# A change to a kernel

A Trainium2 kernel in raw Bass. Each change is traced through the code before it is run; then its result is given, and at the end why.

## The inputs

From the reference program:

~~~python
kernel_name = 'mk_decoder_postln_d1_seqx_r4_0fdf3f'
~~~

The reference program's inputs, by name, type and shape:

~~~text
x: float32 [8, 512, 256]
ctx_512: float32 [8, 1024, 128]
L0_attn_W_qkv: float32 [256, 3072]
L0_attn_RF: float32 [16, 64, 64]
L0_attn_W_out: float32 [1024, 256]
L0_attn_b_out: float32 [256]
L0_xattn_Wk: float32 [256, 256]
L0_xattn_bk: float32 [256]
L0_xattn_Wq: float32 [256, 256]
L0_xattn_bq: float32 [256]
L0_xattn_Wv: float32 [256, 256]
L0_xattn_bv: float32 [256]
L0_xattn_Wck: float32 [128, 256]
L0_xattn_bck: float32 [256]
L0_xattn_Wcq: float32 [256, 256]
L0_xattn_bcq: float32 [256]
L0_xattn_Wcv: float32 [128, 256]
L0_xattn_bcv: float32 [256]
L0_xattn_Wp: float32 [256, 256]
L0_xattn_bp: float32 [256]
L0_ffn_gate_w: float32 [8, 256]
L0_ffn_gate_b: float32 [8]
L0_ffn_w1: float32 [8, 1024, 256]
L0_ffn_b1: float32 [8, 1024]
L0_ffn_w2: float32 [8, 256, 1024]
L0_ffn_b2: float32 [8, 256]
~~~

## The kernel

This version passes the check below. Parts that the changes do not touch are left out, as marked.

~~~python
import numpy as np
import concourse.bass as bass
from concourse import mybir
from contextlib import ExitStack
F32 = mybir.dt.float32
F32R = mybir.dt.float32r
BF16 = mybir.dt.bfloat16
I32 = mybir.dt.int32
U32 = mybir.dt.uint32
ALU = mybir.AluOpType
ACT = mybir.ActivationFunctionType
AX = mybir.AxisListType
P = 128
B, T, C = 8, 512, 256
NT = T // P
KC = C // P
LH, LD = 16, 64
LR = LH * LD
NPAIR = LH // 2
QUAD = 32
NQ = P // QUAD
XH, XD = 16, 16
TC_, CC = 1024, 128
NTC = TC_ // P
E, HID = 8, 1024
# ... lines 26 to 28 left out
SCALE = float(1.0 / np.sqrt(XD))
NEG = -1e30
LOWEST = -3.0e38
HROW = 4 * XD
MROW = HROW // NT
ZW = 32
# ... lines 35 to 51 left out
JN = {name: n for n, (name, _, _, _) in enumerate(JOBS)}
WHO = {name: who for name, who, _, _ in JOBS}
SLOT = {name: slot for name, _, slot, _ in JOBS}
FORMER = {name: former for name, _, _, former in JOBS}
HALF = {"x1a": 0, "x1b": 1, "qc1": 0, "q1": 1, "proj0": 0, "proj1": 1}
ACT_AT = {name: sum(who in "AB" for _, who, _, _ in JOBS[:n + 1]) for name, n in JN.items()}
DVE_AT = {name: sum(who in "DB" for _, who, _, _ in JOBS[:n + 1]) for name, n in JN.items()}
N_ACT, N_DVE = ACT_AT["kf3"], DVE_AT["kf3"]
STAGED = {"kc0": (0, 0, ("qc1", "q1")), "kc1": (1, 0, ("q0", "k1")), "qc0": (0, 0, ("kc0",)), "q0": (1, 0, ("kc1",)),
# ... lines 61 to 63 left out
ST = {n: 16 * (2 if n[0] == "q" else 1) for n in STAGED}
HB = 2
PAIRS = XH // HB
SLOTS = 5
EARLY = 2
BANK = 512
NEARC, NEAR = 4 * 16, 8 * 16
CROSS_AT = {p: sum(16 if q == 0 else 32 for q in range(p % SLOTS, p + 1, SLOTS)) for p in range(PAIRS)}
SELF_AT = {p: sum(0 if q == 0 else 32 for q in range(p % SLOTS, p + 1, SLOTS)) for p in range(PAIRS)}
CROSS = [max(CROSS_AT[p] for p in range(i, PAIRS, SLOTS)) for i in range(SLOTS)]
SELF = [max(SELF_AT[p] for p in range(i, PAIRS, SLOTS)) for i in range(SLOTS)]
MAX_SELF = [[(3, 0)], [(2, 0), (0, 384)], [(1, 0)]]
EXP_SELF = [[(0, 0)], [(1, 0), (3, 384)], [(2, 0)]]
NSELF = len(EXP_SELF)
NU = NSELF + NTC
E_COLS = [512, 512, 256] + [BANK] * NTC
NMU = 2 * NT + len(MAX_SELF)
MBANKS = 3
# ... lines 82 to 88 stand in the diff
def head_half(j, a):
    half = a ^ SWAP[j % 4 // 2]
    return slice(half * LD, (half + 1) * LD)
FIRST_PARTS = [("v", 1, 3), ("qc1", 0, 3), ("q1", 0, 3), ("k1", 0, 3),
# ... lines 93 to 139 stand in the diff
def reciprocals_later():
    order = [e for e in ORDER if e[0] in ("max", "turn")]
    for p in range(PAIRS - 1):
        at = order.index(("turn", p, 0))
        order.insert(min(at + 1 + LATER, order.index(("turn", p + 1, 0))), order[at])
        del order[at]
    return order
DVE_ORDER = reciprocals_later()
RING = [e for e in ORDER if e[0] in ("max", "row", "turn")]
RING_AT = {e: n for n, e in enumerate(RING)}
NRING, NRED = len(RING), sum(e[0] == "max" for e in RING) + 1
# ... lines 151 to 161 stand in the diff
BLANKS = 3
GROUP = 512 // TILE
assert NTILE * TILE >= B * T + E * (TILE - 1) - (TILE - 1)
def decoder(nc, x, xT, ctxT, wqkT, wv_l, rf, w_out, b_out, wk, bk, wq, bq, wv, bv, wck, bck, wcq, bcq,
            wcv, bcv, wp, bp, gate_wT, gate_b, w1T, b1p, w2T, b2, ident_d, mask_qk, mask_kq, sel_d, fold_d,
            tri_d, iota_d, number_d, out, nb=B):
    xs = nc.dram_tensor("xs", [NTILE, TILE, CR], F32, kind="Internal").ap()
    ctx = ExitStack()
    with ctx:
        ident = ctx.enter_context(nc.sbuf_tensor("ident", [P, P], F32))
        eid = ctx.enter_context(nc.sbuf_tensor("eid", [P, NTILE], I32))
        s_moved = ctx.enter_context(nc.semaphore("s_moved"))
        s_w2 = ctx.enter_context(nc.semaphore("s_w2"))
        s_w = [ctx.enter_context(nc.semaphore(f"s_w{i}")) for i in range(2)]
        b1s = [ctx.enter_context(nc.sbuf_tensor(f"b1s{i}", [P, NHC], F32)) for i in range(2)]
        with nc.sbuf_tensor("w2s", [P, E * NHC * C], F32) as w2s, \
                nc.sbuf_tensor("w1s0", [P, KC, HID], F32) as w1s0, nc.sbuf_tensor("w1s1", [P, KC, HID], F32) as w1s1:
            pass
# ... lines 180 to 184 left out
def attentions(nc, x, xT, ctxT, wqkT, wv_l, rf, w_out, b_out, wk, bk, wq, bq, wv, bv, wck, bck,
               wcq, bcq, wcv, bcv, wp, bp, gate_wT, gate_b, w2T, ident_d, mask_qk, mask_kq, sel_d, fold_d,
               tri_d, iota_d, number_d, ident, eid, w2s, w1s, b1s, w1T, b1p, s_moved, s_w2, s_w, xs, nb):
    scr_k = {name: nc.dram_tensor(f"scr_{name}", [PAIRS, HB, XD, 2, w], F32, kind="Internal").ap()
             for name, w in (("k", T), ("kc", TC_))}
    scr_q = {name: nc.dram_tensor(f"scr_{name}", [PAIRS, HB, XD, 2, 2, T], F32, kind="Internal").ap()
             for name in ("q", "qc")}
    ctx = ExitStack()
    with ctx:
        def sb(name, shape, dt=F32):
            return ctx.enter_context(nc.sbuf_tensor(name, shape, dt))
# ... lines 196 to 202 left out
        zt = sb("zt", [P, 2 * NT * HB, VW])
        sb("spare", [P, (NT - 1) * P - 2 * NT * HB * VW])
# ... lines 205 to 213 left out
        hk.append(sb("hk4", [P, T + TC_], F32R))
# ... lines 215 to 217 left out
        es = sb("es", [P, ERING, HB * BANK])
# ... lines 219 to 264 left out
        hq.append(sb("hq4", [P, 2 * T], F32R))
        craw = [sb(f"craw{i}", [P, NT, HB, 3]) for i in range(2)]
        minus = sb("minus", [P, 2], F32R)
        minus_f = sb("minus_f", [P, 2])
        inblock = sb("inblock", [P, NT])
        zk = sb("zk", [P, 2, T // 2])
        rec = sb("rec", [P, 2 * NT * HB])
        yn = sb("yn", [P, 2 * NT * HB, XD])
        y_s = sb("y_s", [P, NT, C])
        psum01 = y_s[:].rearrange("p i c -> p (i c)")
        psum23 = r_s[:].rearrange("p i c -> p (i c)")
        yT_s = g_s[:, :, 0:T]
        lg = sb("lg", [P, NT, E])
        lmax = sb("lmax", [P, NT])
        lw = sb("lw", [P, NT, E])
        tri = sb("tri", [P, P], BF16)
        ones = sb("ones", [P, P], BF16)
        onehot = sb("onehot", [P, NT, E], BF16)
# ... lines 283 to 295 stand in the diff
        used = sb("used", [P, 1])
        anew = sb("anew", [P, E])
        apart = sb("apart", [P, E])
        where = sb("where", [P, NT, E])
        slotf = sb("slotf", [P, NT])
        slot = sb("slot", [P, NT], U32)
        begun = kvh[:].rearrange("p j r -> p (j r)")[:, 0:NTILE * E].rearrange("p (t e) -> p t e", e=E)
        owner = sb("owner", [P, NTILE])
        newer = sb("newer", [P, NTILE])
        known = sb("known", [P, NTILE])
        ps = [ctx.enter_context(nc.psum_tensor(f"ps{i}", [P, 2 * BANK], F32)) for i in range(4)]
        eslot = [ps[2], ps[3]]
        mbank = [ps[0][:, 0:BANK], ps[0][:, BANK:2 * BANK], ps[1][:, 0:BANK]]
        zbank = ps[1][:, BANK:2 * BANK]
        s_const = sem("s_const")
        s_wqk = [sem(f"s_wqk{n}") for n in range(4)]
        s_zrf = sem("s_zrf")
        s_rf = sem("s_rf")
# ... lines 314 to 340 left out
        s_exp = sem("s_exp")
        s_av = sem("s_av")
# ... lines 343 to 346 left out
        s_keep = sem("s_keep")
# ... lines 348 to 359 left out
        def cur(b, per, k):
            return b * per + (per + k)
# ... lines 362 to 367 left out
        NZ = NTILE * TILE // (P * BLANKS)
        assert NZ * P * BLANKS == NTILE * TILE
        @block.sync
        def _(sp):
# ... lines 372 to 393 left out
            const(iota[:], iota_d)
# ... lines 395 to 408 left out
            for n, src in enumerate((bk, bck, bq, bcq)):
                sp.dma_start(bias_c[:, n, :], src.rearrange("(k p) -> p k", p=P),
                             allow_slow_non_contiguous=True).then_inc(s_const, 16)
            for n, src in enumerate((bv, bcv)):
                sp.dma_start(bv_c[:, n, :], src.rearrange("(k p) -> p k", p=P),
                             allow_slow_non_contiguous=True).then_inc(s_const, 16)
            for dst, src in ((bo_bc, b_out), (bp_bc, bp), (gb_bc, gate_b)):
                const(dst[:], src.rearrange("(a c) -> a c", a=1).broadcast_to([P, dst.shape[1]]))
            sp.wait_ge(s_zsel, 1)
            for q in range(NQ):
                for dup in range(2):
                    for half in range(2):
                        row, head = q * QUAD + 4 * dup + 2 * half, 2 * (half * NQ + q)
                        sp.dma_start(sel_f[row:row + 2], sel_d[head:head + 2]).then_inc(s_sel, 16)
# ... lines 423 to 425 left out
            def near(name, done):
                stg, at, _ = STAGED[name]
                to = (hk if name[0] == "k" else hq)[0]
                col = T if name[:2] == "qc" else 0
                for n in range(2):
                    for dup in range(2):
                        row = 2 * n + dup if name[0] == "k" else 2 * dup + n
                        sp.dma_start(to[row:P:4, col:col + T].bitcast(F32), stage[0:HB * XD, stg, n, at:at + T].bitcast(F32)).then_inc(done, 16)
            def store(b, name, done=None):
                stg, at, _ = STAGED[name]
                if WHO[name] == "B":
                    sp.wait_ge(s_dve, cur(b, N_DVE, DVE_AT[name]))
                else:
                    sp.wait_ge(s_low, b * len(POOL_LOW) + (POOL_LOW.index(name) + 1))
# ... lines 440 to 443 left out
                if name[:-1] in scr_k:
                    to = scr_k[name[:-1]][half]
                    sp.dma_start(to.rearrange("p a r w t -> (p a r) w t"),
                                 stage[:, stg, :, at:at + to.shape[-1]].bitcast(F32)).then_inc(s_st[name], 16)
                else:
                    to = scr_q[name[:-1]][half]
                    for w in range(2):
                        sp.dma_start(to[:, :, :, w].rearrange("p a r d t -> (p a r) d t"),
                                     stage[:, stg, :, at:at + T].bitcast(F32)).then_inc(s_st[name], 16)
# ... lines 453 to 456 left out
            def free_slot(b, p):
                if p >= SLOTS:
                    sp.wait_ge(s_sc, cur(b, NEXP, (p - SLOTS + 1) * NU))
# ... lines 460 to 463 left out
            def load_keys(name, p, at, done):
                src = scr_k[name][p].rearrange("a r w t -> (a r w) t")
                rows, cols = src.shape
                sp.dma_start(hk[p % SLOTS][:, at:at + cols].bitcast(F32),
                             src.unsqueeze(1).broadcast_to([rows, 2, cols])).then_inc(done, 16)
            def load_queries(name, p, at, done):
                sp.dma_start(hq[p % SLOTS][:, at:at + T].bitcast(F32),
# ... lines 471 to 513 left out
            sp.wait_ge(s_av, NEXP * (nb + 1))
# ... lines 515 to 525 left out
        def _(pool):
            pool.sem_inc(s_xb, 2)
            pool.sem_inc(s_cut, PAIRS * NSELF)
            nc.gpsimd.iota(rowno[:], [[0, 1]], base=0, channel_multiplier=1).then_inc(s_rows, 1)
# ... lines 530 to 538 left out
            with pool.Fori(0, nb) as b:
# ... lines 540 to 551 left out
                for n, name in enumerate(POOL_LOW):
                    stg, at, _ = STAGED[name]
                    pool.wait_ge(s_act, cur(b, N_ACT, ACT_AT[name]))
                    nc.gpsimd.tensor_tensor(stage[:, stg, 1, at:at + T], whole[:, n, :],
                                            stage[:, stg, 0, at:at + T].bitcast(F32), ALU.subtract).then_inc(s_low, 1)
                def cut(p, n):
                    k = p * NU + n
                    pool.wait_ge(s_exp, cur(b, NEXP, k + 1))
                    pool.sem_inc(s_past, 1)
                    for j, col in EXP_SELF[n]:
                        block = es[:, k % ERING, :].rearrange("p (a c) -> p a c", a=HB)[:, :, col:col + P]
                        last = nc.gpsimd.affine_select(block, block, [[0, HB], [1, P]], ALU.is_ge, 0.0, base=0,
                                                       channel_multiplier=-1)
                    last.then_inc(s_cut, 1)
                def results(p):
                    pool.wait_ge(s_rec, b * (PAIRS - 1) + (p + 1))
                    pool.sem_inc(s_past, 1)
                    nc.gpsimd.tensor_tensor(yn[:], zt[:, :, 0:XD], rec[:].unsqueeze(2).broadcast_to([P, 2 * NT * HB, XD]),
                                            ALU.mult).then_inc(s_yn, 1)
                    pool.wait_ge(s_yn, b * (PAIRS - 1) + (p + 1))
                    pool.sem_inc(s_past, 1)
                    rows = sums_of()
                    nc.gpsimd.tensor_tensor(y_s[:, :, p * HB * XD:(p + 1) * HB * XD], rows[:, 0], rows[:, 1],
                                            ALU.add).then_inc(s_ys, 1)
                for kind, p, n in ORDER:
                    if kind == "exp" and n < NSELF:
                        cut(p, n)
                    elif kind == "turn" and p < PAIRS - 1:
# ... lines 580 to 584 left out
                for i in range(NT):
                    nc.gpsimd.indirect_dma_start(
                        xs_rows, bass.IndirectOffsetOnAxis(slot[:, i:i + 1], 0), x1[:, i, :], None,
                        bounds_check=NTILE * TILE - 1).then_inc(s_moved, 16)
# ... lines 589 to 591 left out
        def _(pe):
            mm, tr = nc.tensor.matmul, nc.tensor.transpose
            pe.sem_inc(s_ring, NRING)
            pe.sem_inc(s_sc, NEXP)
            pe.sem_inc(s_av, NEXP)
# ... lines 597 to 627 left out
            def ring_slot(b, entry):
                n = RING_AT[entry]
                if n >= MBANKS:
                    kind, p, _ = former = RING[n - MBANKS]
                    if kind == "row":
                        pe.wait_ge(s_mrow, cur(b, PAIRS, p + 1))
                    elif kind == "turn" and former != LAST_TURN:
# ... lines 635 to 638 left out
            def max_unit(b, p, m):
                n, a = divmod(m, HB)
# ... lines 641 to 650 left out
                pb, at = ring_slot(b, ("max", p, m)), slice(a * HROW, (a + 1) * HROW)
                if n >= 2 * NT:
                    for t, col in MAX_SELF[n - 2 * NT]:
                        w = (t + 1) * P
                        last = mm(pb[:, col:col + w], hq[i][at, t * P:(t + 1) * P], hk[i][at, 0:w], start=True, stop=True)
                else:
                    t, half = divmod(n, 2)
                    last = mm(pb, hq[i][at, T + t * P:T + (t + 1) * P],
                              hk[i][at, T + half * BANK:T + (half + 1) * BANK], start=True, stop=True)
                last.then_inc(s_ring, 1)
            def maxima_rows(b, p):
                pb = ring_slot(b, ("row", p, 0))
                pe.wait_ge(s_max, cur(b, PAIRS, p + 1))
                tr(pb[:, 0:P], mpad[:], ident[:]).then_inc(s_ring, 1)
            def exp_scores(b, p, n):
                i, k = p % SLOTS, p * NU + n
# ... lines 667 to 670 left out
                pe.wait_ge(s_exp, cur(b, NEXP, k - 1))
                pb = [eslot[k % 2][:, a * BANK:(a + 1) * BANK] for a in range(HB)]
                rows = [slice(a * HROW, (a + 1) * HROW) for a in range(HB)]
                w = int(n >= NSELF)
                neg = [minus[at, w:w + 1].broadcast_to([HROW, P]) for at in rows]
                turned = range(HB - 1, -1, -1)
                if n < NSELF:
                    for j, col in EXP_SELF[n]:
                        w = T - j * P
                        for a in turned:
                            mm(pb[a][:, col:col + w], hk[i][rows[a], j * P:(j + 1) * P], hq[i][rows[a], j * P:T],
                               start=True, stop=False)
                        for a in turned:
                            last = mm(pb[a][:, col:col + w], neg[a], mrow[p % 2][rows[a], j * P:T], start=False, stop=True)
                else:
                    j = n - NSELF
                    for a in turned:
                        mm(pb[a], hk[i][rows[a], T + j * P:T + (j + 1) * P], hq[i][rows[a], T:2 * T], start=True, stop=False)
                    for a in turned:
                        last = mm(pb[a], neg[a], mrow[p % 2][rows[a], :], start=False, stop=True)
                last.then_inc(s_sc, 1)
# ... lines 692 to 699 stand in the diff
                else:
                    pe.wait_ge(s_exp, cur(b, NEXP, p * NU + n + 1))
                z = zbank[:, 0:T // 2] if own else zbank[:, T // 2:T]
                for j, col in (EXP_SELF[n] if own else [(n - NSELF, 0)]):
                    first = j if own else 0
                    for f in range(2):
                        tiles = [t for t in (f, f + 2) if t >= first]
                        if not tiles:
                            continue
                        for a in range(HB):
                            at = a * BANK + col + (tiles[0] - first) * P
                            weights = e[:, at:at + P] if len(tiles) == 1 else \
                                e[:, a * BANK + col:a * BANK + col + T].rearrange("p (c f t) -> p c f t", c=2, f=2)[:, :, f, :] \
                                if first == 0 else e[:, at:at + 3 * P].rearrange("p (c t) -> p c t", c=3)[:, 0:3:2, :]
                            row = (f * HB + a) * ZW
                            last = mm(z[row:row + VW, (2 - len(tiles)) * P:2 * P], (va if own else vca)[:, j, p * HB + a, :], weights,
                                      start=n in (0, NSELF), stop=n in (NSELF - 1, NU - 1))
# ... lines 717 to 723 stand in the diff
                        last = tr(pb[:, col:col + P], zk[:, w, c * P:(c + 1) * P], ident[:])
                last.then_inc(s_ring, 1)
            def qfeat(i):
                def fill(t, halves=(0, 1)):
                    for a in halves:
                        j = 2 * i + a
                        for c in range(KC):
                            last = mm(t[:, a * T:(a + 1) * T], wqf[:, c, j * P:(j + 1) * P],
                                      xT_s[:, c, :], start=c == 0, stop=c == KC - 1)
                    return last
                return fill
            def kfeat(i):
                def fill(t, halves=(0, 1)):
                    for half in halves:
                        for c in range(KC):
                            last = mm(t[:, half * 512:(half + 1) * 512], xT_s[:, c, i * P:(i + 1) * P],
                                      wkf[:, c, half * 512:(half + 1) * 512], start=c == 0, stop=c == KC - 1)
                    return last
# ... lines 742 to 752 left out
            for c in range(KC):
                last = mm(ps[0][:, 0:C], bv_c[:, 0, c:c + 1].broadcast_to([P, P]), wp_s[:, c, :], start=c == 0, stop=c == KC - 1)
# ... lines 755 to 757 left out
            with pe.Fori(0, nb) as b:
# ... lines 759 to 792 left out
                def kvprod(t):
                    for j in range(NPAIR):
                        for c in range(KC):
                            for a in range(2):
                                at, own = head_half(j, a), slice(j * P + a * LD, j * P + (a + 1) * LD)
                                last = mm(t[at, j * LD:(j + 1) * LD], wvl[:, c, own], g_s[:, c, own],
# ... lines 799 to 807 left out
                def mprod(k):
                    def fill(t):
                        for first in range(2):
                            for s in range(2):
                                n = 2 * s + first
                                for a in range(2):
                                    at, j = head_half(4 * k + n, a), 4 * k + n
                                    last = mm(t[a * LD:(a + 1) * LD, n * C:(n + 1) * C], kvh[at, j, :], wo[at, j, :],
# ... lines 816 to 883 left out
                def rows(src, w, tiles=range(NT)):
                    def fill(t):
                        for n, i in enumerate(tiles):
# ... lines 887 to 902 left out
                for kind, p, n in ORDER:
                    if kind == "max":
                        max_unit(b, p, n)
                    elif kind == "row":
                        maxima_rows(b, p)
                    elif kind == "exp":
                        exp_scores(b, p, n)
                    elif kind == "weigh":
                        weigh(b, p, n)
                    elif kind == "turn":
                        turn_results(b, p)
                    elif p == "v":
                        part(b, p, n, values)
                    elif p in ("qc1", "q1", "k1"):
                        job(b, p, proj({"qc1": wcq_s, "q1": wq_s, "k1": wk_s}[p], 1))
                    elif p == "qf0" and n == 0:
                        pe.wait_ge(s_x, (b + 2) * 32)
                        part(b, p, n, qfeat(0))
                    elif kind == "part":
# ... lines 922 to 925 left out
                job(b, "proj0", rows(yT_s, wp_s, (0, 1)), act="yT")
                job(b, "proj1", rows(yT_s, wp_s, (2, 3)))
# ... lines 928 to 934 left out
                    for i in range(NT):
                        for c in range(KC):
                            last = mm(t[:, i * E:(i + 1) * E], x1T[:, c, i * P:(i + 1) * P], gw_s[:, c, :],
                                      start=c == 0, stop=c == KC - 1)
                    return last
                job(b, "gate", gate, act="x2T")
                part(b, "kf2", 1, kfeat(2))
                def rank(t):
                    mm(t[:, 0:NT * E], tri[:], onehot[:].rearrange("p i e -> p (i e)"), start=True, stop=False)
                    for i in range(NT - 1):
                        mm(t[:, (i + 1) * E:NT * E], ones[:], onehot[:, i].unsqueeze(1).broadcast_to([P, NT - 1 - i, E]),
                           start=False, stop=i == NT - 2)
                    for i in range(NT):
                        last = mm(t[:, NT * E:(NT + 1) * E], ones[:], onehot[:, i], start=i == 0, stop=i == NT - 1)
                    return last
                job(b, "rank", rank, dve="gate")
                job(b, "kf3", kfeat(3))
        @block.scalar
# ... lines 953 to 959 stand in the diff
            def relu_k(i, t):
                return nc.scalar.activation(phik[:, i, :], t[:], ACT.Relu)
            for n in range(2 * NQF):
                act.wait_ge(s_early, n + 1)
                (relu_q(n, ps[n]) if n < NQF else relu_k(n - NQF, ps[n - NQF])).then_inc(s_relu, 1)
            act.wait_ge(s_relu, 2 * NQF)
            act.sem_inc(s_act, N_ACT)
            with act.Fori(0, nb) as b:
                def full(name):
                    act.wait_ge(s_tile, cur(b, NJ, JN[name] + 1))
                    if name in HALF:
                        return ps[SLOT[name]][:, HALF[name] * BANK:(HALF[name] + 1) * BANK]
                    return ps[SLOT[name]]
                t = full("g0")
                nc.scalar.activation(g_s[:, 0, :], t[:], ACT.Copy).then_inc(s_act, 1)
                def high_part(name, bias_n, m, w, last=True):
                    stg, at, before = STAGED[name]
                    t = full(name)
                    for n in before:
                        act.wait_ge(s_st[n], cur(b, ST[n], 0 if n in LAST_STAGED else ST[n]))
                    high = nc.scalar.activation(stage[:, stg, 0, at:at + w], t[:, 0:w], ACT.Identity,
# ... lines 981 to 984 left out
                nc.scalar.activation(g_s[:, 1, :], t[:], ACT.Copy).then_inc(s_act, 1)
# ... lines 986 to 988 left out
                nc.scalar.activation(kvh[:], t[:, 0:NPAIR * LD].rearrange("p (j r) -> p j r", j=NPAIR),
                                     ACT.Copy).then_inc(s_act, 1)
                for k in range(2):
                    t = full(f"m{k}")
                    nc.scalar.activation(m_s[:, 4 * k:4 * k + 4, :], t[:].rearrange("p (a c) -> p a c", a=4),
                                         ACT.Copy).then_inc(s_act, 1)
                for k in range(2):
                    t = full(f"vc{k}")
                    nc.scalar.activation(vca[:, 4 * k:4 * k + 4, :, 0:XD], t[:].rearrange("p (a h d) -> p a h d", a=4, h=XH),
                                         ACT.Copy).then_inc(s_act, 1)
                high_part("kc1", 1, 1, TC_)
                nc.scalar.activation(x1T[:, 0, :], full("x1a"), ACT.Copy).then_inc(s_act, 1)
# ... lines 1001 to 1003 left out
                def whole_part(name, bias_n):
                    t = full(name)
                    high_part(name, bias_n, 1, T, last=False)
                    nc.scalar.activation(whole[:, POOL_LOW.index(name), :], t[:, 0:T], ACT.Identity,
                                         bias=bias_c[:, bias_n, 1:2]).then_inc(s_act, 1)
                def values():
                    nc.scalar.activation(va[:, :, :, 0:XD], full("v")[:].rearrange("p (i h d) -> p i h d", i=NT, h=XH),
                                         ACT.Copy).then_inc(s_act, 1)
                def maxima_rows(p):
                    n = RING_AT["row", p, 0]
                    act.wait_ge(s_ring, cur(b, NRING, n + 1))
                    if p >= 2:
                        act.wait_ge(s_sc, cur(b, NEXP, (p - 1) * NU))
                    for t in range(NT):
                        last = nc.scalar.activation(mrow[p % 2][:, t * P:(t + 1) * P], mbank[n % MBANKS][:, 0:P],
                                                    ACT.Copy, scale=inblock[:, t:t + 1])
                    last.then_inc(s_mrow, 1)
                def exp_unit(p, n):
                    w, k = E_COLS[n], p * NU + n
                    act.wait_ge(s_sc, cur(b, NEXP, k + 1))
                    act.wait_ge(s_av, cur(b, NEXP, k + 1 - ERING))
# ... lines 1025 to 1035 stand in the diff
                    act.wait_ge(s_ys, cur(b, PAIRS, p))
                    tv = mbank[s % MBANKS].rearrange("p (n d) -> p n d", d=ZW)
                    nc.scalar.activation(zt[:], tv[:, :, 0:VW], ACT.Copy).then_inc(s_zt, 1)
                for kind, p, n in ORDER:
                    if kind == "row":
                        maxima_rows(p)
                    elif kind == "turn" and p < PAIRS - 1:
                        turned(p)
# ... lines 1044 to 1050 stand in the diff
                        act.wait_ge(s_nearc, (b + 1) * NEARC)
                        whole_part("qc1", 3)
                    elif p == "q1":
                        act.wait_ge(s_near, (b + 1) * NEAR)
                        whole_part("q1", 2)
                    elif p == "k1":
                        whole_part("k1", 0)
                    elif kind == "part" and n == 1:
                        relu_q(int(p[-1]), full(p)).then_inc(s_act, 1)
                t = full("yT")
                nc.scalar.activation(yT_s, t[:].rearrange("p (c t) -> p c t", c=KC), ACT.Copy).then_inc(s_act, 1)
                relu_q(3, full("qf3")).then_inc(s_act, 1)
                for n in LAST_STAGED:
                    act.wait_ge(s_st[n], cur(b, ST[n], ST[n]))
                for i in range(2):
                    relu_k(i, full(f"kf{i}")).then_inc(s_act, 1)
                t = full("x2T")
                nc.scalar.activation(x1T[:], t[:].rearrange("p (c t) -> p c t", c=KC), ACT.Copy).then_inc(s_act, 1)
# ... lines 1069 to 1071 left out
        def _(dve):
            v = nc.vector
            steps = [0]
# ... lines 1075 to 1088 left out
            v.memset(place[:], 0.0)
            v.memset(room[:], 0.0)
            v.memset(used[:], 0.0)
            v.memset(owner[:], 0.0)
            for e in range(E):
                v.memset(rank8[:, e:e + 1], float(E - e))
            v.memset(zk[:], 0.0).then_inc(s_setup, 1)
            dve.wait_ge(s_setup, 1)
            for n in range(BLANKS):
                last = v.memset(blank[:, n * CR + C:(n + 1) * CR], NOBODY)
            last.then_inc(s_setup, 1)
            for n, w in enumerate((wqf, wkf)):
                for c in range(KC):
                    dve.wait_ge(s_wprod, 2 * n + c + 1)
                    last = v.tensor_copy(w[:, c, :], ps[2 * n + c][:])
            last.then_inc(s_setup, 1)
            dve.wait_ge(s_const, 16 * LOADS)
            v.tensor_copy(causal[:, (NT - 1) * P:NT * P], r_s[:, 0, 0:P])
# ... lines 1107 to 1113 stand in the diff
            v.reduce_sum(inblock[:], ident[:].rearrange("p (a t c) -> p t a c", a=HB, t=NT), AX.XY)
            v.tensor_tensor(bv_c[:, 0, :], bv_c[:, 0, :], bv_c[:, 1, :], ALU.add).then_inc(s_fold, 1)
            dve.wait_ge(s_sel, 16 * SEL_DMA)
            v.tensor_copy(sel[:], sel_f).then_inc(s_setup, 1)
            dve.wait_ge(s_rows, 1)
            v.tensor_scalar(rowin[:], rowno[:], QUAD - 1, None, ALU.bitwise_and).then_inc(s_rows, 1)
            dve.wait_ge(s_rows, 2)
            v.tensor_scalar(minus[:], minus_f[:], -1.0, None, ALU.mult)
            v.tensor_scalar(lowrow[:], rowin[:], 4.0, -1.0, ALU.is_ge, ALU.mult).then_inc(s_rows, 1)
            dve.wait_ge(s_rows, 3)
            dve.wait_ge(s_early, 2 * NQF + 1)
            v.tensor_tensor(bp_bc[:], ps[0][:, 0:C], bp_bc[:], ALU.add).then_inc(s_fold, 1)
            dve.wait_ge(s_fold, 2)
            dve.sem_inc(s_dve, N_DVE)
            def other_sums(psums):
                v.tensor_tensor(psum23, phik[:, 2, :], phik[:, 3, :], ALU.add).then_inc(s_psum, 1)
                dve.wait_ge(s_psum, psums)
                v.tensor_tensor(psum01, psum01, psum23, ALU.add).then_inc(s_psum, 1)
            dve.wait_ge(s_relu, 2 * NQF)
            other_sums(2)
            with dve.Fori(0, nb) as b:
                def step(ins):
                    steps[0] += 1
                    ins.then_inc(s_dstep, 1)
                    dve.wait_ge(s_dstep, b * NSTEP + steps[0])
# ... lines 1139 to 1155 left out
                v.scalar_tensor_tensor(rT[:], rhi[:].bitcast(F32), lowrow[:, 0:1], den[:], ALU.mult, ALU.add).then_inc(s_dve, 1)
                def low_part(name, bias_n, m, w):
                    stg, at, _ = STAGED[name]
                    t = full(name)
                    dve.wait_ge(s_act, cur(b, N_ACT, ACT_AT[name]))
                    for c in range(0, w, 512):
                        last = v.scalar_tensor_tensor(stage[:, stg, 1, at + c:at + c + 512], t[:, c:c + 512],
                                                      bias_c[:, bias_n, m:m + 1],
                                                      stage[:, stg, 0, at + c:at + c + 512].bitcast(F32), ALU.add, ALU.subtract)
                    last.then_inc(s_dve, 1)
                for k in range(4):
# ... lines 1167 to 1169 left out
                    v.tensor_tensor(phiq[:, 2 * k:2 * k + 2, :], phiq[:, 2 * k:2 * k + 2, :],
                                    t[:].rearrange("p (a t) -> p a t", a=2), ALU.mult).then_inc(s_dve, 1)
# ... lines 1172 to 1194 left out
                def reduce(p, m):
                    s = RING_AT["max", p, m]
                    n, a = divmod(m, HB)
# ... lines 1198 to 1205 left out
                    else:
                        t, half = divmod(n, 2)
                        last = v.reduce_max(craw[p % 2][:, t, a:a + 1, 1 + half], pb, AX.X)
                    last.then_inc(s_red, 1)
                    if m == MAXES - 1:
                        dve.wait_ge(s_red, cur(b, NRED, RED_AT["max", p, m]))
                        if p:
                            dve.wait_ge(s_ring, cur(b, NRING, RING_AT["row", p - 1, 0] + 1))
                        rows = mpad[:].rearrange("p (a t c) -> p t a c", a=HB, t=NT)
                        v.tensor_tensor(rows[:, :, :, 0:2], craw[p % 2][:, :, :, 0:2], craw[p % 2][:, :, :, 0:3:2],
# ... lines 1216 to 1219 left out
                def last_results():
# ... lines 1221 to 1226 left out
                    v.tensor_tensor(yn[:], tv[:, :, 0:XD], rec[:].unsqueeze(2).broadcast_to([P, 2 * NT * HB, XD]),
                                    ALU.mult).then_inc(s_red, 1)
                    dve.wait_ge(s_red, cur(b, NRED, RED_AT["turn", p, 0]))
                    rows = sums_of()
                    v.tensor_tensor(y_s[:, :, p * HB * XD:(p + 1) * HB * XD], rows[:, 0], rows[:, 1], ALU.add).then_inc(s_ys, 1)
                    dve.wait_ge(s_ys, cur(b, PAIRS, p + 1))
                for kind, p, n in DVE_ORDER:
                    if kind == "max":
                        reduce(p, n)
                    elif kind == "turn" and p == PAIRS - 1:
                        last_results()
                    elif kind == "turn":
                        reciprocals(p)
                dve.wait_ge(s_xb, cur(b, 2, 2))
                residual("proj0", 0)
                residual("proj1", 1)
                layer_norm()
                t = full("gate")
                step(v.tensor_tensor(lg[:], t[:, 0:NT * E].rearrange("p (i e) -> p i e", i=NT),
                                     gb_bc[:].unsqueeze(1).broadcast_to([P, NT, E]), ALU.add))
                step(v.reduce_max(lmax[:], lg[:], AX.X))
                step(v.tensor_tensor(lw[:], lg[:], lmax[:].unsqueeze(2).broadcast_to([P, NT, E]), ALU.is_ge))
                step(v.tensor_tensor(lw[:], lw[:], rank8[:].unsqueeze(1).broadcast_to([P, NT, E]), ALU.mult))
                step(v.reduce_max(lmax[:], lw[:], AX.X))
                v.tensor_tensor(onehot[:], lw[:], lmax[:].unsqueeze(2).broadcast_to([P, NT, E]),
                                ALU.is_equal).then_inc(s_dve, 1)
                t = full("rank")
                v.tensor_copy(ranked[:], t[:, 0:(NT + 1) * E]).then_inc(s_dve, 1)
                dve.wait_ge(s_dve, cur(b, N_DVE, DVE_AT["rank"]))
                within, total = ranked[:, 0:NT * E].rearrange("p (i e) -> p i e", i=NT), ranked[:, NT * E:(NT + 1) * E]
# ... lines 1257 to 1264 stand in the diff
                step(v.tensor_scalar(first[:], first[:], used[:, 0:1], None, ALU.add))
                step(v.scalar_tensor_tensor(anew[:], first[:, 0:E], float(TILE), room[:], ALU.mult, ALU.subtract))
                step(v.tensor_tensor(apart[:], place[:], anew[:], ALU.subtract))
                step(v.tensor_tensor(where[:], within, by_tile(room), ALU.is_lt))
                step(v.tensor_tensor(where[:], where[:], by_tile(apart), ALU.mult))
                step(v.tensor_tensor(where[:], where[:], by_tile(anew), ALU.add))
                step(v.tensor_tensor(where[:], where[:], within, ALU.add))
                step(v.tensor_tensor(where[:], where[:], onehot[:], ALU.mult))
                step(v.reduce_sum(slotf[:], where[:], AX.X))
                v.tensor_copy(slot[:], slotf[:]).then_inc(s_route, 1)
                step(v.tensor_tensor(begun, upto[:].unsqueeze(2).broadcast_to([P, NTILE, E]),
                                     first[:, 0:E].unsqueeze(1).broadcast_to([P, NTILE, E]), ALU.is_ge))
                v.tensor_scalar(known[:], upto[:], used[:, 0:1], None, ALU.is_lt)
                step(v.reduce_sum(newer[:], begun, AX.X))
                step(v.tensor_tensor(owner[:], owner[:], newer[:], ALU.subtract))
                step(v.tensor_tensor(owner[:], owner[:], known[:], ALU.mult))
                step(v.tensor_tensor(owner[:], owner[:], newer[:], ALU.add))
                v.tensor_scalar(eid[:], owner[:], 1.0, None, ALU.subtract).then_inc(s_eid, 1)
                step(v.scalar_tensor_tensor(apart[:], over[:], 0.0, apart[:], ALU.is_le, ALU.mult))
                step(v.tensor_tensor(place[:], apart[:], anew[:], ALU.add))
                v.scalar_tensor_tensor(room[:], fresh[:], float(TILE), over[:], ALU.mult, ALU.subtract)
# ... lines 1286 to 1289 left out
            assert steps[0] == NSTEP, steps[0]
def layer_norm_steps(v, step, src, dst, stats, mv, nwt, nwi, done, n=NT):
# ... lines 1292 to 1294 left out
    v.tensor_scalar(mv[:, 0, :], mv[:, 0, :], 0.5, None, ALU.mult)
    v.tensor_scalar(mv[:, 1, :], mv[:, 1, :], 1.0 / C, LN_EPS, ALU.mult, ALU.add)
    step(v.scalar_tensor_tensor(mv[:, 3, :], mv[:, 2, :], 0.25, mv[:, 2, :], ALU.mult, ALU.mult))
# ... lines 1298 to 1300 left out
    step(v.tensor_scalar(nwi[:, 1, :], nwi[:, 0, :], -1.0, float(0x5F3759DF), ALU.mult, ALU.add))
    y0 = nwi[:, 1, :].bitcast(F32)
    for k in range(3):
        a, t2, y1 = nwt[:, 1, :], nwt[:, 2, :], nwt[:, 3 + k % 2, :]
        step(v.scalar_tensor_tensor(a, y0, -0.5, y0, ALU.mult, ALU.mult))
        step(v.tensor_tensor(t2, a, ve, ALU.mult))
        step(v.scalar_tensor_tensor(y1, t2, 1.5, y0, ALU.add, ALU.mult))
        y0 = y1
    for i in range(n):
        last = v.tensor_scalar(dst[:, i, :], src[:, i, :], mv[:, 0, i:i + 1], y0[:, i:i + 1],
                               ALU.subtract, ALU.mult)
# ... lines 1312 to 1317 left out
def experts(nc, ident, eid, w2s, w1s, b1s, s_moved, s_w2, s_w, xs, w1T, b1p, b2, out):
    ctx = ExitStack()
    with ctx:
        def sb(name, shape, dt=F32):
            return ctx.enter_context(nc.sbuf_tensor(name, shape, dt))
# ... lines 1323 to 1330 left out
        xinT = [sb(f"xinT{i}", [P, KC, TILE]) for i in range(2)]
        hT = [sb(f"hT{i}", [P, NHC, TILE]) for i in range(2)]
# ... lines 1333 to 1340 left out
        py = [ctx.enter_context(nc.psum_tensor(f"py{i}", [P, TH, 512], F32)) for i in range(2)]
# ... lines 1342 to 1360 left out
        def _(sp):
# ... lines 1362 to 1365 left out
            sp.dma_start(b2s[:], b2.rearrange("e c -> (e c)").unsqueeze(0).broadcast_to([P, E * C])).then_inc(s_b2, 16)
# ... lines 1367 to 1381 left out
        def _(pool):
# ... lines 1383 to 1386 left out
            def begin(t, i, landed, former=None):
# ... lines 1388 to 1390 left out
                nc.gpsimd.tensor_tensor(base[i][:], xin[i][:, :, 0:C],
                                        b2s[:, bass.ds(e * C, C)].unsqueeze(1).broadcast_to([P, TH, C]), ALU.add)
# ... lines 1393 to 1420 left out
        def _(pe):
# ... lines 1422 to 1424 left out
            def turn(i):
                for k in range(KC):
                    for n in range(TH):
                        last = tr(px[:, k * TILE + n * P:k * TILE + (n + 1) * P], xin[i][:, n, k * P:(k + 1) * P], ident[:])
# ... lines 1429 to 1432 left out
            def tile(tt, i, more=True):
# ... lines 1434 to 1436 left out
                for c in range(NH2):
                    g = i * NH2 + c
                    pe.wait_ge(s_ha, tt * (2 * NH2) + (2 * NH2 + g - 1))
                    for a in range(GROUP):
                        for k in range(KC):
                            last = mm(ph[g % 2][:, a * TILE:(a + 1) * TILE],
# ... lines 1443 to 1445 left out
                if more:
# ... lines 1447 to 1461 left out
        def _(act):
            act.sem_inc(s_ha, 2 * NH2)
            def copy_turned(i):
                nc.scalar.activation(xinT[i][:], px[:, 0:KC * TILE].rearrange("p (k t) -> p k t", k=KC), ACT.Copy).then_inc(s_xc, 1)
            act.wait_ge(s_xt, 1)
            copy_turned(0)
            def tile(tt, i, more=True):
                for c in range(NH2):
                    g = i * NH2 + c
                    act.wait_ge(s_h, tt * (2 * NH2) + (2 * NH2 + g + 1))
                    for a in range(GROUP):
                        last = nc.scalar.activation(hT[i][:, GROUP * c + a, :], ph[g % 2][:, a * TILE:(a + 1) * TILE],
                                                    ACT.Relu, bias=b1s[i][:, GROUP * c + a:GROUP * c + a + 1])
                    last.then_inc(s_ha, 1)
                if more:
# ... lines 1477 to 1483 left out
        def _(dve):
            v = nc.vector
            steps = [0]
            dve.sem_inc(s_yr, 2)
            def tile(tt, i):
                def tile_step(ins):
                    steps[0] += 1
                    ins.then_inc(s_step, 1)
                    dve.wait_ge(s_step, tt * E_STEPS + steps[0])
# ... lines 1493 to 1505 left out
            assert steps[0] == E_STEPS, steps[0]
            steps[0] = 0
            tile(NTILE // 2, 0)
_ORDER = ("x xT ctxT wqkT wv_l rf w_out b_out wk bk wq bq wv bv wck bck wcq bcq wcv bcv wp bp "
          "gate_wT gate_b w1T b1p w2T b2 ident mask_qk mask_kq sel fold tri iota number").split()
def kernel(**inputs):
# ... lines 1512 to 1527 left out
    at = np.arange(P)
    a["ident"] = np.eye(P, dtype=np.float32)
    a["mask_qk"] = np.where(at[None, :] <= at[:, None], 0, NEG).astype(np.float32)
    a["mask_kq"] = np.where(at[:, None] <= at[None, :], 0, NEG).astype(np.float32)
# ... lines 1532 to 1538 left out
    a["tri"] = (at[:, None] < at[None, :]).astype(np.float32)
    a["iota"] = np.ascontiguousarray(np.broadcast_to(np.arange(B * NT, dtype=np.float32), (P, B * NT)))
    a["number"] = a["iota"] * P + at[:, None].astype(np.float32)
    nc = _bacc.Bacc("TRN2", target_bir_lowering=False, num_devices=1)
    arrays, args = {}, []
    for name in _ORDER:
        arrays[f"in_{name}"] = c(a[name])
        args.append(nc.dram_tensor(f"in_{name}", a[name].shape, mybir.dt.from_np(a[name].dtype), kind="ExternalInput").ap())
    args.append(nc.dram_tensor("out_0", (B, T, C), F32, kind="ExternalOutput").ap())
# ... lines 1548 to 1550 left out
~~~

## The check

Each version is built for the chip and then run in the instruction-level simulator with its race detector on. The run must end, and the outputs must be finite and agree with the reference within bounds. A version can fail by a data race, a semaphore race, a deadlock, NaN or inf, wrong values, a read of memory that it has not written, or a refusal by the build. The simulator fills memory that was never written with NaN and refuses most reads of bytes that still belong to an earlier tile. The race detector takes semaphore waits and drains, with what follows from them, as order. Queue order serves between TensorE's matmuls and transposes, except in the row-tile case below; on another engine it does not order a compute instruction's write after an earlier compute instruction's read, whatever the distance. It also counts as data races, when nothing orders them, two engines on one PSUM bank and 32-partition quadrant, reads included; two matmuls from different row tiles of one tiling mode into one bank and quadrant; and two Pool instructions in which different Q7 cores both read or both write the same 16 partitions, the cores being counted from each operand's start partition. A wait on an engine's compute instruction covers its earlier compute instructions. Most reads of SBUF or PSUM bytes last written under another tensor's name are refused, padding included.

## Change 1, to the kernel above

~~~diff
--- before.py
+++ after.py
@@ -82,7 +82,9 @@
 MAXES = NMU * HB
 ERING = 4
 AHEAD = 8
-ROW_AFTER = (4, 6)
+ROW_AFTER = 4
+MORE, MORE_CYCLES = 2, 2
+CYCLE = 3
 BEHIND = 4
 LATER = 2
 SWAP = (0, 1)
@@ -93,47 +95,38 @@
                ("qf0", 0, 4), ("qf0", 1, 4), ("qf1", 0, 4), ("qf1", 1, 4)]
 PARTS = {"v": 2, "qf0": 2, "qf1": 2, "qf2": 2, "qf3": 2, "kf2": 2}
 def heads_order():
-    maxima = []
-    for p in range(PAIRS):
-        maxima += [("max", p, m) for m in range(MAXES)]
-    for p in range(PAIRS):
-        at = maxima.index(("max", p, MAXES - 1)) + 1 + (ROW_AFTER[p % 2] if p + 1 < PAIRS else 0)
-        maxima.insert(at, ("row", p, 0))
+    maxima = [("max", p, m) for p in range(PAIRS) for m in range(MAXES)]
+    order, rows, turns, kept = [], list(range(PAIRS)), [], []
     def take(count):
-        taken = []
-        while maxima and (count or maxima[0][0] == "row"):
-            count -= maxima[0][0] == "max"
-            taken.append(maxima.pop(0))
-        return taken
-    order = []
+        order.extend(maxima[:count])
+        del maxima[:count]
+    def row_if_due(behind):
+        p = rows[0] if rows else None
+        if rows and (PAIRS - p - 1) * MAXES - behind >= len(maxima):
+            order.append(("row", rows.pop(0), 0))
     for name, part, count in FIRST_PARTS:
-        order += take(count)
+        take(count)
+        row_if_due(ROW_AFTER)
         order.append(("part", name, part))
-    order += take(MAXES + AHEAD - sum(count for _, _, count in FIRST_PARTS))
-    turns, late = [], []
+    take(MAXES + AHEAD - sum(count for _, _, count in FIRST_PARTS))
     steps = PAIRS * NU
-    for k in range(0, steps + BEHIND, 2):
-        weighed = late + [m for m in (k - BEHIND, k - BEHIND + 1) if m >= 0]
-        late = []
+    for k in range(0, steps + BEHIND, CYCLE):
         if turns:
             order.append(turns.pop())
-        for m in weighed:
-            if m % NU == 0 and m and order[-1] == ("keep", m // NU - 1, 0):
-                late.append(m)
-                continue
+        for m in range(max(0, k - BEHIND), min(steps, k - BEHIND + CYCLE)):
             order.append(("weigh", *divmod(m, NU)))
-            if m % NU == NU - 1:
-                order.append(("keep", m // NU, 0))
+            if m % NU == NSELF - 1:
+                kept.append(("keep", m // NU, 0))
+            elif m % NU == NU - 1:
+                kept.append(("keep", m // NU, 1))
                 turns.append(("turn", m // NU, 0))
-        order += take(1)
-        if k < steps:
-            order.append(("exp", *divmod(k, NU)))
-        order += take(HB)
-        if k + 1 < steps:
-            order.append(("exp", *divmod(k + 1, NU)))
-        order += take(1)
-        order += [("weigh", *divmod(m, NU)) for m in late]
-        late = []
+        order.extend(kept)
+        kept = []
+        take(1)
+        for n in range(k, min(steps, k + CYCLE)):
+            order.append(("exp", *divmod(n, NU)))
+            take(HB if n + 1 < k + CYCLE else 1 + (MORE if k < MORE_CYCLES * CYCLE else 0))
+        row_if_due(min(ROW_AFTER, len(maxima)) if maxima else 0)
     assert not maxima
     return order + [("part", "qf2", 0)] + turns + [("part", "qf2", 1)]
 ORDER = heads_order()
@@ -151,11 +144,13 @@
 LAST_TURN = ("turn", PAIRS - 1, 0)
 RED_AT = {e: sum(f[0] == "max" or f == LAST_TURN for f in RING[:n + 1]) for n, e in enumerate(RING)}
 NEXP = PAIRS * NU
+KEPT_AT = {(p, n): sum(f[0] == "keep" for f in ORDER[:i]) for i, (kind, p, n) in enumerate(ORDER) if kind == "weigh"}
+KEEP_AFTER = {(p, n): sum(f[0] == "weigh" for f in ORDER[:i]) for i, (kind, p, n) in enumerate(ORDER) if kind == "keep"}
 TILE = 128
 TH = TILE // P
 NTILE = (B * T + E * (TILE - 1)) // TILE
 assert NTILE % 2 == 1
-MORE = T // TILE
+MORE_TILES = T // TILE
 CR = C + 1
 E_STEPS = 30
 NOBODY = float(1 << 20)
@@ -283,13 +278,13 @@
         iota = sb("iota", [P, B * NT])
         number = sb("number", [P, B * NT])
         upto = sb("upto", [P, NTILE])
-        full_at = sb("full_at", [P, MORE])
+        full_at = sb("full_at", [P, MORE_TILES])
         below = sb("below", [P, E + 1, E])
         ranked = sb("ranked", [P, (NT + 1) * E])
         place = sb("place", [P, E])
         room = sb("room", [P, E])
         over = sb("over", [P, E])
-        more = sb("more", [P, E, MORE])
+        more = sb("more", [P, E, MORE_TILES])
         fresh = sb("fresh", [P, E])
         prior = sb("prior", [P, E + 1, E])
         first = sb("first", [P, E + 1])
@@ -692,8 +687,8 @@
             def weigh(b, p, n):
                 if p == 0 and n == 0:
                     pe.wait_ge(s_vone, b + 1)
-                if n == 0:
-                    pe.wait_ge(s_keep, cur(b, PAIRS, p))
+                if n == 0 or KEPT_AT[p, n] > KEPT_AT[p, n - 1]:
+                    pe.wait_ge(s_keep, cur(b, 2 * PAIRS, KEPT_AT[p, n]))
                 e, own = es[:, (p * NU + n) % ERING], n < NSELF
                 if own:
                     pe.wait_ge(s_cut, cur(b, PAIRS * NSELF, p * NSELF + n + 1))
@@ -717,7 +712,7 @@
                 last.then_inc(s_av, 1)
             def turn_results(b, p):
                 pb = ring_slot(b, ("turn", p, 0))
-                pe.wait_ge(s_keep, cur(b, PAIRS, p + 1))
+                pe.wait_ge(s_keep, cur(b, 2 * PAIRS, 2 * p + 2))
                 for w in range(2):
                     for c in range(2):
                         col = (w * 2 + c) * P
@@ -953,7 +948,7 @@
         def _(act):
             act.sem_inc(s_mrow, PAIRS)
             act.sem_inc(s_exp, NEXP)
-            act.sem_inc(s_keep, PAIRS)
+            act.sem_inc(s_keep, 2 * PAIRS)
             act.sem_inc(s_zt, PAIRS - 1)
             def relu_q(i, t):
                 return nc.scalar.activation(phiq[:, 2 * i:2 * i + 2, :], t[:].rearrange("p (a t) -> p a t", a=2), ACT.Relu)
@@ -1025,11 +1020,11 @@
                     nc.scalar.activation(es[:, k % ERING, :].rearrange("p (a c) -> p a c", a=HB)[:, :, 0:w],
                                          eslot[k % 2][:].rearrange("p (a c) -> p a c", a=HB)[:, :, 0:w],
                                          ACT.Exp, scale=SCALE).then_inc(s_exp, 1)
-                def keep(p):
-                    act.wait_ge(s_av, cur(b, NEXP, (p + 1) * NU))
-                    if p:
+                def keep(p, w):
+                    act.wait_ge(s_av, cur(b, NEXP, KEEP_AFTER[p, w]))
+                    if p and w == 0:
                         act.wait_ge(s_ring, cur(b, NRING, RING_AT["turn", p - 1, 0] + 1))
-                    nc.scalar.activation(zk[:].rearrange("p w t -> p (w t)"), zbank, ACT.Copy).then_inc(s_keep, 1)
+                    nc.scalar.activation(zk[:, w, :], zbank[:, w * (T // 2):(w + 1) * (T // 2)], ACT.Copy).then_inc(s_keep, 1)
                 def turned(p):
                     s = RING_AT["turn", p, 0]
                     act.wait_ge(s_ring, cur(b, NRING, s + 1))
@@ -1044,7 +1039,7 @@
                     elif kind == "exp":
                         exp_unit(p, n)
                     elif kind == "keep":
-                        keep(p)
+                        keep(p, n)
                     elif p == "v":
                         values()
                     elif p == "qc1":
@@ -1107,7 +1102,7 @@
             v.tensor_copy(tri[:], y_s[:, 0, 0:P])
             v.tensor_copy(upto[:, 0:B * NT], iota[:])
             v.tensor_scalar(upto[:, B * NT:NTILE], iota[:, 0:NTILE - B * NT], float(B * NT), None, ALU.add)
-            v.tensor_scalar(full_at[:], iota[:, 0:MORE], float(TILE), None, ALU.mult)
+            v.tensor_scalar(full_at[:], iota[:, 0:MORE_TILES], float(TILE), None, ALU.mult)
             v.tensor_tensor(below[:], iota[:, 0:E + 1].unsqueeze(2).broadcast_to([P, E + 1, E]),
                             iota[:, 0:E].unsqueeze(1).broadcast_to([P, E + 1, E]), ALU.is_gt)
             v.reduce_sum(minus_f[:], ident[:].rearrange("p (b c) -> p c b", c=MROW)[:, 0:2, :], AX.X)
@@ -1257,8 +1252,8 @@
                 def by_tile(of):
                     return of[:].unsqueeze(1).broadcast_to([P, NT, E])
                 step(v.tensor_tensor(over[:], total, room[:], ALU.subtract))
-                step(v.tensor_tensor(more[:], over[:].unsqueeze(2).broadcast_to([P, E, MORE]),
-                                     full_at[:].unsqueeze(1).broadcast_to([P, E, MORE]), ALU.is_gt))
+                step(v.tensor_tensor(more[:], over[:].unsqueeze(2).broadcast_to([P, E, MORE_TILES]),
+                                     full_at[:].unsqueeze(1).broadcast_to([P, E, MORE_TILES]), ALU.is_gt))
                 step(v.reduce_sum(fresh[:], more[:], AX.X))
                 step(v.tensor_tensor(prior[:], below[:], fresh[:].unsqueeze(1).broadcast_to([P, E + 1, E]), ALU.mult))
                 step(v.reduce_sum(first[:], prior[:], AX.X))
~~~

### Trace

1. Hunks in order.
- Constants: `ROW_AFTER` becomes 4; new `MORE, MORE_CYCLES = 2, 2`, `CYCLE = 3`.
- `heads_order`: cycles of three exp and three weigh units; rows placed by `row_if_due`; two keeps per pair, appended after the cycle's weighs; `late` removed. Touches `ORDER`, `RING`, `mbank`, `es`, `eslot`, `mrow`, `zbank`.
- New tables `KEPT_AT`, `KEEP_AFTER`.
- Old `MORE` renamed `MORE_TILES` (five uses: `full_at`, `more`).
- `weigh`: new `s_keep` condition and value.
- `turn_results`: `s_keep` value `2 * p + 2`, period `2 * PAIRS`.
- ScalarE preload of `s_keep`: 16.
- `keep(p, w)`: copies half of `zbank` into `zk[:, w, :]`; waits `s_av` for `KEEP_AFTER`.
- Dispatch `keep(p, n)`.

2. Numbers. PAIRS = 8, NSELF = 3, NU = 11, NEXP = 88, NMU = 11, MAXES = 22, 176 max units, ERING = 4, BEHIND = 4. The rename keeps the shapes at T // TILE = 4, and the new `MORE` is used only in `heads_order`.

3. Does `assert not maxima` hold? The preamble takes 22 + 8 = 30. A cycle takes 1 + 2 + 2 + 1 = 6, and cycles k = 0, 3 take 8. After cycle c (k = 3c, c ≥ 1), 40 + 6c are taken; 176 is reached in c = 23. The assert holds.

4. Row placement. Row p is due when taken ≥ 22(p + 1) + behind. FIRST_PARTS counts accumulate to 3, 6, 9, 12, 16, 20, 24, 28, so row 0 (26) precedes the last part. Then row 1 (48) ends c = 2, row 2 (70) c = 5, row 3 (92) c = 9, row 4 (114) c = 13, row 5 (136) c = 16, row 6 (158) c = 20, row 7 c = 23. The first exp of pair p is k = 11p, in cycles 3, 7, 11, 14, 18, 22, 25 for p = 1..7. Each row precedes its pair's exps. The ScalarE `maxima_rows` wait `s_sc ≥ (p - 1) * NU` asks for exps of pair p − 2, which lie earlier (row 2 at c = 5 needs 11 exps, 18 issued). No cycle here.

5. Can the `es` ring of 4 hold three exps per cycle? Cycle k issues weighs k−4, k−3, k−2, then exps k, k+1, k+2. `exp_unit` waits `s_av ≥ k + 1 - ERING`: exp k+2 needs weigh k−2 complete, which is earlier in the same cycle. Weigh k−2 needs `s_exp ≥ k − 1`, from the previous cycle. `exp_scores` waits `s_exp ≥ k − 1` before reusing `eslot[k % 2]`; that exp needs weigh k−6 only. The ring closes without deadlock. The last cycle is k = 90, with weighs 86, 87: all 88 are issued, and `turns` carries turn 7 to the tail.

6. Weigh groups by cycle: {0,1}, {2,3,4}, {5,6,7}, {8,9,10}, {11,12,13}, ..., {20,21,22}, {23,24,25}, ..., {32,33,34}, {35,36,37}. keep(0,0) follows weigh 4, keep(0,1) weigh 10, keep(1,0) weigh 13, keep(1,1) weigh 22 (= pair 2, n = 0), keep(2,0) weigh 25, keep(2,1) weigh 34, keep(3,0) weigh 37.

7. Is a half overwritten before it is kept? Weigh (2,0) and weighs (3,0), (3,1) precede keep(1,1) and keep(2,1), but they write `zbank[:, 0:T // 2]`, whose keep (p−1, 0) is long counted in KEPT_AT. For (2,0): KEPT_AT = 3, which covers keep(1,0). Weigh (0,3), (0,4) precede keep(0,0) but write columns 256..511. Data is not overwritten. ScalarE reads against matmul writes in the same bank: `keep` waits for all weighs ahead of it in ORDER (`KEEP_AFTER`), and the next weigh has a larger KEPT_AT than its predecessor, so it waits for that keep. Example: weigh 5, KEPT_AT 1 > 0. When the next weigh has n = 0 (weigh 11) the `n == 0` arm waits for 2. The two engines never share the bank unordered.

8. Do the written-bits of `zbank` suffer? Both halves lie in one bank, `ps[1][:, BANK:2 * BANK]`. The Trainium skill, PSUM — Partial Sum Buffer, states that a first matmul clears the bits of the whole bank on the quadrants it writes. `start=n in (0, NSELF)` fires in TensorE program order, and the weighs stay in order m = 0, 1, 2, ..., so the self group (n = 0..2) ends before the cross group starts, and the cross group ends at n = 10 before the next self start. Clearing touches bits, not data, so the late keep of the other half reads finished sums. In unit n = 0 each of the four (f, a) matmuls has its own row block `(f * HB + a) * ZW`, one quadrant each. Values are intact.

9. `zk` against `turn_results`. The turn waits `s_keep ≥ 2p + 2`, that is keep(p,1), keeps being counted in order (p,0), (p,1). The turn is popped at the start of the cycle after keep(p,1). keep(p,0) waits for turn p−1 on `s_ring`; is that turn earlier in ORDER? keep(0,1) in the cycle of {8,9,10}, turn 0 opens the cycle {11,12,13}, keep(1,0) follows it. keep(1,1) after 22, turn 1 opens {23,24,25}, keep(2,0) follows. keep(2,1) after 34, turn 2, then keep(3,0) after 37. Unit n = 10 and the next n = 2 are three apart, so they never share a cycle. keep(p,1) has no ring wait, but keep(p,0) before it on ScalarE has waited for the whole turn, whose `s_ring` increment is on the last transpose.

10. Across trips of b. `cur(b, 16, k)` = 16b + 16 + k with preload 16 and 16 increments a trip: consistent. Weigh (0,0) waits for all keeps of the former trip. keep(0,0) has no ring wait for turn 7 of trip b−1; it waits `s_av` for weighs of trip b, which TensorE issues after that turn, and the Trainium skill, TensorE: Matmul & The Clock Gate, says matmuls complete in program order. Closed.

11. Ring of `mbank`. `ring_slot` waits for the consumer of entry n − 3. With a turn as former, the consumer is ScalarE `turned`, which sits in ORDER position and waits `s_ys ≥ p` from Pool `results(p−1)`; that needs the VectorE reciprocal, delayed two max entries in DVE_ORDER but never beyond the next turn. All of these lie earlier in ORDER than the waiting entry. The final combine in `reduce` waits for row p−1, placed before pair p's last max. The waits at the head of `max_unit`, `exp_scores` and `reciprocals` are left out and cannot be traced; the maxima run at most about two pairs ahead, within SLOTS = 5. Pool `cut(p, n)` follows ORDER and precedes `results` dependencies without a cycle: weigh needs the cut of its own unit, from an earlier cycle.

12. Weighing. Apart from Pool's wait for the VectorE reciprocal, delayed two max entries in DVE_ORDER, every printed wait points backward in ORDER, and counts agree. The riskiest new access is the ScalarE read of one half of `zbank` while the other half is mid-accumulation; it is closed by `act.wait_ge(s_av, cur(b, NEXP, KEEP_AFTER[p, w]))` on one side and the `KEPT_AT[p, n] > KEPT_AT[p, n - 1]` wait on the other. The version is expected to pass.

Verdict before the run: it passes the check (chance of passing: 80 in 100).

### Result

The version passed the check. It also gave the right result on a Trainium2 chip.

## Why change 1 passed

A near version failed with a data race:

~~~text
PsumBankConflict: PSUM bank conflict (core 0): Activation READ(ps1) and the earlier PE WRITE(ps1) both use PSUM bank 3, partitions 0-31, and nothing orders them: the earlier instruction is PE instruction #332 and engine Activation is only synchronized with PE instructions through #327.
Prior Instruction I-1279 :  PE Matmult wait:S[s_exp]>=R[PE_tmp_1276] out=[dt.float32@ps1_set+768:[[1024, 17], [1, 256]]] in=[dt.float32@es_set:[[4096, 128], [256, 2], [1, 128]], dt.float32@vca_set+272:[[2176, 128], [1, 17]]] start_tensor_calc=False stop_tensor_calc=False tile_size=(128, 32) tile_position=(0, 0) 
[cut]
~~~

From that version to this one:

~~~diff
--- before.py
+++ after.py
@@ -97,5 +97,5 @@
 def heads_order():
     maxima = [("max", p, m) for p in range(PAIRS) for m in range(MAXES)]
-    order, rows, turns = [], list(range(PAIRS)), []
+    order, rows, turns, kept = [], list(range(PAIRS)), [], []
     def take(count):
         order.extend(maxima[:count])
@@ -117,8 +117,10 @@
             order.append(("weigh", *divmod(m, NU)))
             if m % NU == NSELF - 1:
-                order.append(("keep", m // NU, 0))
+                kept.append(("keep", m // NU, 0))
             elif m % NU == NU - 1:
-                order.append(("keep", m // NU, 1))
+                kept.append(("keep", m // NU, 1))
                 turns.append(("turn", m // NU, 0))
+        order.extend(kept)
+        kept = []
         take(1)
         for n in range(k, min(steps, k + CYCLE)):
@@ -143,4 +145,6 @@
 RED_AT = {e: sum(f[0] == "max" or f == LAST_TURN for f in RING[:n + 1]) for n, e in enumerate(RING)}
 NEXP = PAIRS * NU
+KEPT_AT = {(p, n): sum(f[0] == "keep" for f in ORDER[:i]) for i, (kind, p, n) in enumerate(ORDER) if kind == "weigh"}
+KEEP_AFTER = {(p, n): sum(f[0] == "weigh" for f in ORDER[:i]) for i, (kind, p, n) in enumerate(ORDER) if kind == "keep"}
 TILE = 128
 TH = TILE // P
@@ -684,8 +688,6 @@
                 if p == 0 and n == 0:
                     pe.wait_ge(s_vone, b + 1)
-                if n == 0:
-                    pe.wait_ge(s_keep, cur(b, 2 * PAIRS, 2 * p - 1))
-                if n == NSELF:
-                    pe.wait_ge(s_keep, cur(b, 2 * PAIRS, 2 * p))
+                if n == 0 or KEPT_AT[p, n] > KEPT_AT[p, n - 1]:
+                    pe.wait_ge(s_keep, cur(b, 2 * PAIRS, KEPT_AT[p, n]))
                 e, own = es[:, (p * NU + n) % ERING], n < NSELF
                 if own:
@@ -1020,5 +1022,5 @@
                                          ACT.Exp, scale=SCALE).then_inc(s_exp, 1)
                 def keep(p, w):
-                    act.wait_ge(s_av, cur(b, NEXP, p * NU + (NU if w else NSELF)))
+                    act.wait_ge(s_av, cur(b, NEXP, KEEP_AFTER[p, w]))
                     if p and w == 0:
                         act.wait_ge(s_ring, cur(b, NRING, RING_AT["turn", p - 1, 0] + 1))
~~~

The riskiest place is `zbank`. Its self half and its cross half share one PSUM bank, and `keep(p, w)` now reads one half on ScalarE while TensorE may still accumulate into the other. The rule comes from the Trainium skill, PSUM — Partial Sum Buffer: two engines on one bank and quadrant collide even at disjoint columns. The message agrees.

The near version guarded by half, not by bank. Its prior instruction I-1279 writes `ps1_set+768`, the cross half, with start false. It reads `vca_set+272` (j = 1, head 0), so it is the first matmul of weigh (0, 4). The reading instruction is cut from the message. The only ScalarE read of this bank in `ORDER` between exp 4, which weigh 4 waits for, and exp 6, whose scores follow weigh 4 on TensorE, is keep(0, 0), which waited on `s_av` only for `p * NU + NSELF` = 3 weighs. The wait at `n == NSELF`, for `2 * p` = 0 keeps of the trip, did not hold back weighs 3 and 4.

Here `order.extend(kept)` places the keep after the cycle's weighs {2, 3, 4}. `act.wait_ge(s_av, cur(b, NEXP, KEEP_AFTER[p, w]))` then asks for 5 weighs, which covers that matmul. On the other side, `KEPT_AT[p, n] > KEPT_AT[p, n - 1]` makes weigh 5 wait for 1 keep, and the `n == 0` arm does the same for weigh 11 with 2 keeps. Every keep but keep(7, 1) thus sits between two ordered weighs. The near version on a chip: not run.

The trace in hindsight. Step 7 decided it. It treated both halves of `zbank` as one bank and closed both directions, with `KEEP_AFTER` and with the `KEPT_AT` comparison, which are the lines the near version lacked. 

Step 11 rested on left-out lines: the turn arm of `ring_slot`, and the waits at the head of `max_unit`, `exp_scores` and `reciprocals`. The pass settles that these held under the new order in the simulator, and the chip run gave the right result.

To carry over. When a copy out of PSUM is split so that part of a bank is read while matmuls still write another part, check both directions by bank and quadrant, not by columns. The reader must wait for every earlier matmul into the bank and quadrants that it reads, and the next matmul into them must wait for that read.
